# A change to a kernel

A Trainium2 kernel in raw Bass. Each change is traced through the code before it is run; then its result is given, and at the end why.

## The inputs

From the reference program:

~~~python
kernel_name = 'mk_xattn_ffn_d1_seqx_r4_aa7a8a'
~~~

The reference program's inputs, by name, type and shape:

~~~text
x: float32 [4, 512, 512]
ctx_2048: float32 [4, 512, 512]
L0_xattn_ln_w: float32 [512]
L0_xattn_ln_b: float32 [512]
L0_xattn_wq: float32 [2048, 512]
L0_xattn_wq_scale: float32 []
L0_xattn_q_in_scale: float32 [512]
L0_xattn_wqx: float32 [2048, 512]
L0_xattn_wqx_scale: float32 []
L0_xattn_qx_in_scale: float32 [512]
L0_xattn_wk: float32 [1024, 512]
L0_xattn_wk_scale: float32 []
L0_xattn_k_in_scale: float32 [512]
L0_xattn_wv: float32 [1024, 512]
L0_xattn_wv_scale: float32 []
L0_xattn_v_in_scale: float32 [512]
L0_xattn_w_kv_x: float32 [2048, 512]
L0_xattn_qln_w: float32 [128]
L0_xattn_qln_b: float32 [128]
L0_xattn_kln_w: float32 [128]
L0_xattn_kln_b: float32 [128]
L0_xattn_qxln_w: float32 [128]
L0_xattn_qxln_b: float32 [128]
L0_xattn_kxln_w: float32 [128]
L0_xattn_kxln_b: float32 [128]
L0_xattn_wproj: float32 [512, 4096]
L0_xattn_proj_w_scale: float32 []
L0_xattn_proj_in_scale: float32 []
L0_xattn_proj_smooth: float32 [4096]
L0_ffn_wq_gate: int32 [1408, 512]
L0_ffn_s_gate: float32 [1408]
L0_ffn_wq_up: int32 [1408, 512]
L0_ffn_s_up: float32 [1408]
L0_ffn_wq_down: int32 [512, 1408]
L0_ffn_s_down: float32 [512]
~~~

## The kernel

This version passes the check below. Parts that the changes do not touch are left out, as marked.

~~~python
from contextlib import ExitStack
import numpy as np
import concourse.bass as bass
from concourse import mybir
F32 = mybir.dt.float32
BF16 = mybir.dt.bfloat16
I16 = mybir.dt.int16
I32 = mybir.dt.int32
ALU = mybir.AluOpType
ACT = mybir.ActivationFunctionType
AX_X = mybir.AxisListType.X
P = 128
B, T, DM = 4, 512, 512
NTOK = B * T
G, D = 8, 128
HPG = 2
NH = G * HPG
CH = DM // P
TT = T // P
HID = 1408
HC = HID // P
SETS = 4
GW = 8 * D
HEADS = 2 * HPG
UNITS = HEADS * TT
TILES = 2 * TT
EPS = 1e-5
FP8_MAX = 448.0
EXPONENT = 0x7F80
# ... lines 30 to 35 stand in the diff
                  ("smooth", NH * 2), ("s_gate", HC), ("s_up", HC), ("proj_in", 1), ("proj_w", 1)):
    COLS[_name] = (sum(n for _, n in COLS.values()), _n)
NCOLS = sum(n for _, n in COLS.values())
def block_kernel(nc, x, ctx_t, w_group, w_proj, w_gate, w_up, w_down, cols, s_down, out):
    x_tiles = x.rearrange("(b t p) d -> b p t d", b=B, p=P)
    out_tiles = out.rearrange("(b t p) d -> b t p d", b=B, p=P)
    ctx_chunks = ctx_t.rearrange("(c p) t -> c p t", p=P)
    wg_chunks = w_group.rearrange("g (c p) n -> g c p n", p=P)
    heads_dram = nc.dram_tensor("quantised_heads", (B, G, P, HEADS * T), BF16, kind="Internal").ap()
    stack = ExitStack()
    with stack:
        def sb(name, shape, dt):
            return stack.enter_context(nc.sbuf_tensor(name, shape, dt))
        def psum(name):
            return stack.enter_context(nc.psum_tensor(name, [P, 512], F32))
        def sem(name):
# ... lines 52 to 61 stand in the diff
        pscale = sb("pscale", [P, 1], F32)
        centre = sb("centre", [P, 8], F32)
        minus_half = sb("minus_half", [P, 8], F32)
        stats = sb("stats", [P, TT, 6], F32)
        moments = sb("moments", [P, TT, 2], F32)
        spread = sb("spread", [P, TT], F32)
        rstd = sb("rstd", [P, TT], F32)
        w_sum = sb("w_sum", [P, 8], F32)
        w_mean = sb("w_mean", [P, 8], F32)
        neg_max = sb("neg_max", [P, 4], F32)
        p_sum = sb("p_sum", [P, 4], F32)
# ... lines 73 to 90 left out
        def c_(name, i=0, n=1):
            at = COLS[name][0] + i
            return col[:, at:at + n]
        carve = Carve(wide)
        xq = carve([SETS, CH, NTOK], BF16)
        ctx_hi = carve([CH, NTOK], BF16)
        ctx_lo = carve([CH, NTOK], BF16)
        PART, PAR = CH * GW, 2 * CH * GW
        w_bf = carve([2 * PAR], BF16)
        carve = Carve(wide)
        wp = carve([G * HEADS, DM], BF16)
        wgu = carve([CH, 2 * HID], BF16)
        wd = carve([HC, DM], BF16)
        stage = carve([2, 4096], F32)
        h_hi = carve([HC, T], BF16)
        h_lo = carve([HC, T], BF16)
        zt_hi = carve([CH, T], BF16)
        zt_lo = carve([CH, T], BF16)
        carve = Carve(stage.rearrange("p a b -> p (a b)").bitcast(BF16))
        silu = carve([2, T], F32)
        hid = carve([2, T], F32)
        scaled = carve([2, DM], F32)
        carve = Carve(local)
# ... lines 114 to 124 stand in the diff
        v_hi = carve([2, 2, TT, D], BF16)
        v_lo = carve([2, 2, TT, D], BF16)
        pt_hi = carve([2, TT, T], BF16)
        pt_lo = carve([2, TT, T], BF16)
        heads = carve([HEADS, T], BF16)
        y = carve([2, T], BF16)
        mag = carve([T], BF16)
        summed = carve([T], BF16)
# ... lines 133 to 136 left out
        p_norm = carve([2, T], F32)
        carve = Carve(local)
        heads_in = carve([G, HEADS, T], BF16)
        x1 = carve([2 * TT * DM], F32)
        x_res = carve([TT, DM], F32)
        z3 = carve([TT, DM], F32)
        y_out = carve([2, DM], F32)
        sdown = carve([DM], F32)
        ps_s = [psum(f"ps_s{i}") for i in range(2)]
        ps_pt = [psum(f"ps_pt{i}") for i in range(2)]
        ps_pj = [psum(f"ps_pj{i}") for i in range(2)]
# ... lines 148 to 153 stand in the diff
        ident_zero = sem("ident_zero")
        ones_set = sem("ones_set")
        const_ready = sem("const_ready")
        scales_ready = sem("scales_ready")
        x_loaded = sem("x_loaded")
        ctx_loaded = sem("ctx_loaded")
        ctx_hi_done = sem("ctx_hi_done")
        ctx_lo_done = sem("ctx_lo_done")
        ln_step = sem("ln_step")
        ln_var = sem("ln_var")
# ... lines 164 to 170 stand in the diff
        w_loaded = sem("w_loaded")
        w_step = sem("w_step")
        w_centred = sem("w_centred")
        w_scaled = sem("w_scaled")
        w_hi_done = sem("w_hi_done")
        w_ready = sem("w_ready")
# ... lines 177 to 179 left out
        vlo_done = sem("vlo_done")
# ... lines 181 to 194 left out
        ptlo_done = sem("ptlo_done")
        pv_done = sem("pv_done")
        y_done = sem("y_done")
        heads_done = sem("heads_done")
        heads_stored = sem("heads_stored")
# ... lines 200 to 218 left out
        out_stored = [sem(f"out_stored{i}") for i in range(2)]
        LN_STEPS = 2 * TT
        QUANT_STEPS = 4
        N_STAGE, PROJ_PIECES, GATE_UP_PIECES = 10, 4, 4
        SLOTS = B * UNITS
# ... lines 224 to 231 stand in the diff
        STAGE_SLOTS = [SLOTS - UNITS + 2 + 3 * n for n in range(PROJ_PIECES)]
        CONVERT_LAG = 6
        def slots(last):
            return range(SLOTS + (TAIL if last else 0))
        def unit_at(slot, lag, first):
            u = slot - lag
            return [u] if u < SLOTS and (u >= 0 or not first) else []
        def head_at(slot, lag, first):
            u = slot - lag - (TT - 1)
            return [u // TT] if u % TT == 0 and u < SLOTS and (u >= 0 or not first) else []
        def tile_at(slot, lag, first, last):
            k, odd = divmod(slot - lag - 1, 2)
            n = GROUP_TILES - TILES if last else GROUP_TILES
            return [k] if not odd and k < n and (k >= 0 or not first) else []
        def prep_at(slot, lag, last):
            return [c for c in range(CH) if PREP_FIRST + PREP_STEP * c + lag == slot and not last]
        def tile_place(k):
            return (k // TILES + 1) % 2, k % TILES
        def stage_pieces(wp_d, wg_d, wu_d, wd_d):
# ... lines 251 to 254 left out
            for k, src in enumerate((wg_d, wu_d)):
                v = src.rearrange("(c p) n -> p c n", p=P)
# ... lines 257 to 260 left out
            pieces.append((v[:, 6:HC], wd[:, 6:HC], -128.0))
            return pieces
# ... lines 263 to 278 stand in the diff
                src, dst, _ = pieces[n]
                if n >= 2:
                    sp.wait_ge(stage_done, n - 1)
                rows, width = src.shape[1], src.shape[2]
                view = stage[:, n % 2, 0:rows * width].bitcast(src.dtype)
                sp.dma_start(view.rearrange("p (r w) -> p r w", w=width), src).then_inc(stage_loaded[n % 2], 16)
            pieces = stage_pieces(w_proj, w_gate, w_up, w_down)
# ... lines 286 to 294 stand in the diff
                            dst = heads_dram[H // HEADS % B, bass.ds(g + H // GROUP_HEADS, 1)]
                            sp.dma_start(dst.rearrange("o p n -> (o p) n"), heads.rearrange("p h t -> p (h t)"))\
                                .then_inc(heads_stored, 16)
                    if last and slot in STAGE_SLOTS:
                        if slot == STAGE_SLOTS[0]:
                            sp.wait_ge(proj_done, GROUP_TILES * G)
                        stage_load(STAGE_SLOTS.index(slot))
            group(0, True, False)
            with sp.Fori(1, G - 1) as g:
                group(g, False, False)
            group(G - 1, False, True)
            sp.wait_ge(heads_done, B * HEADS * G)
            sp.dma_start(sdown[:], s_down).then_inc(sdown_in, 16)
            sp.wait_ge(heads_stored, 16 * (B * G + FREE))
            sp.dma_start(heads_in.rearrange("p g h t -> p g (h t)"),
                         heads_dram[0].rearrange("g p n -> p g n")).then_inc(heads_back, 16)
            sp.dma_start(x_res[:], x_tiles[0]).then_inc(x_back, 16)
            for n in range(PROJ_PIECES, N_STAGE):
                stage_load(n)
            def store(b, tt):
                sp.wait_ge(out_ready, TT * b + tt + 1)
                dst = out_tiles[b, tt] if isinstance(b, int) else out_tiles[bass.ds(b, 1), tt].rearrange("o p d -> (o p) d")
                sp.dma_start(dst, y_out[:, tt % 2]).then_inc(out_stored[tt % 2], 16)
            with sp.Fori(1, B) as b:
                sp.wait_ge(pj_done, TT * b)
                sp.dma_start(heads_in.rearrange("p g h t -> p g (h t)"),
                             heads_dram[bass.ds(b, 1)].rearrange("o g p n -> p (o g) n")).then_inc(heads_back, 16)
                sp.wait_ge(x1_done, TT * b)
                sp.dma_start(x_res[:], x_tiles[bass.ds(b, 1)].rearrange("o p t d -> (o p) t d")).then_inc(x_back, 16)
                for tt in range(TT):
                    store(b - 1, tt)
            for tt in range(TT):
                store(B - 1, tt)
            for stored in out_stored:
                sp.wait_ge(stored, 16 * (B * TT // 2 + FREE))
# ... lines 330 to 349 stand in the diff
                dst = ps_pj[i % 2]
                if half == 0 and not (isinstance(t, int) and t < 2):
                    pe.wait_ge(qn_done, t - 1)
                cross = i >= TT
                jobs = []
                if not cross:
                    jobs.append((0, 256, [(xq[:, 0, c, tok], c, part) for c in range(CH) for part in range(2)]))
                    jobs.append((256, 128, [(xq[:, 2, c, tok], c, part) for c in range(CH) for part in range(2)]))
                    jobs.append((384, 128, [(xq[:, 3, c, tok], c, part) for c in range(CH) for part in range(2)]))
                else:
                    jobs.append((0, 256, [(xq[:, 1, c, tok], c, part) for c in range(CH) for part in range(2)]))
                    jobs.append((256, 256, [(ctx_hi[:, c, tok], c, part) for c in range(CH) for part in range(2)] +
                                           [(ctx_lo[:, c, tok], c, 0) for c in range(CH)]))
                for at, n, terms in (jobs[:1] if half == 0 else jobs[1:]):
                    for k, (lhs, c, part) in enumerate(terms):
                        last = mm(dst[:, at:at + n], lhs, w_at(par, part, c, cross * 512 + at, n),
# ... lines 366 to 368 left out
            def turn_qk(i, t):
                pe.wait_ge(qn_done, t + 1)
                pe.wait_ge(full_done, t)
# ... lines 372 to 378 stand in the diff
                for half in range(2):
                    project(0, i, half, 0, i)
                if i >= 1:
                    turn_qk(i - 1, i - 1)
            turn_qk(TILES - 1, TILES - 1)
            def group(g, first, last):
                for slot in slots(last):
                    for u in unit_at(slot, 0, first):
                        b, head, qt = u // UNITS, u // TT % HEADS, u % TT
                        cross, hh = head // HPG, head % HPG
                        if u % (UNITS // 2) == 0:
                            pe.wait_ge(qklo_done, TILES * (B * g + b) + TT * (1 + cross))
                        if not first or u >= 2:
                            pe.wait_ge(exp_done, SLOTS * g + u - 1)
                        qs = slice(qt * P, (qt + 1) * P)
                        q_h, q_l = qk_hi[:, b % 2, cross, hh, qs], qk_lo[:, b % 2, cross, hh, qs]
                        k_h, k_l = qk_hi[:, b % 2, cross, 2], qk_lo[:, b % 2, cross, 2]
# ... lines 396 to 401 stand in the diff
                            pe.wait_ge(ptlo_done, SLOTS * g + u - 1)
                        for tc in range(TT):
                            last_tr = tr(ps_pt[u % 2][:, tc * P:(tc + 1) * P], p_norm[:, u % 2, tc * P:(tc + 1) * P],
                                         ident[:])
# ... lines 406 to 430 stand in the diff
                group(g, False, False)
            group(G - 1, False, True)
            def out_projection(b):
                pe.wait_ge(heads_back, 16 * (b + 1))
                for tt in range(TT):
                    if tt >= 2:
                        pe.wait_ge(x1_done, TT * b + tt - 1)
                    for f in range(G * HEADS):
                        last = mm(ps_s[tt % 2][:], heads_in[:, f // HEADS, f % HEADS, tt * P:(tt + 1) * P], wp[:, f],
# ... lines 440 to 446 stand in the diff
                    for c in range(CH):
                        last = tr(ps_pt[tt % 2][:, c * P:(c + 1) * P], z3[:, tt, c * P:(c + 1) * P], ident[:])
# ... lines 449 to 477 left out
            with pe.Fori(1, B) as b:
# ... lines 479 to 482 left out
            down(B - 1, False)
        @block.scalar
        def _(act):
            a = nc.scalar.activation
            act.sem_inc(y_done, FREE)
# ... lines 488 to 508 stand in the diff
                a(sq[:], ps_pj[i % 2][:, 0:3 * D], ACT.Square).then_inc(sq_done, 1)
            def v_part(b, i, t):
                a(v_hi[:, b % 2, i // TT, i % TT], ps_pj[i % 2][:, 3 * D:4 * D], ACT.Copy).then_inc(vhi_done, 1)
            def qk_part(b, i, t):
                act.wait_ge(qt_done, t + 1)
                act.wait_ge(qklo_done, t)
                cross, ts = i // TT, slice((i % TT) * P, (i % TT + 1) * P)
                w, bias = qscaled[:, 2 * cross:2 * cross + 1], qscaled[:, 2 * cross + 1:2 * cross + 2]
                kw, kb = ("kxln_w", "kxln_b") if cross else ("kln_w", "kln_b")
# ... lines 518 to 521 left out
                a(qk_full[:, 2 * D:3 * D], k_in, ACT.Identity, bias=c_(kb), scale=c_(kw)).then_inc(full_done, 1)
            act.wait_ge(xq_done, B * CH)
# ... lines 524 to 529 left out
            def convert(n):
                src, dst, offset = stage_pieces(w_proj, w_gate, w_up, w_down)[n]
                act.wait_ge(stage_loaded[n % 2], 16 * (n // 2 + 1))
                rows, width = src.shape[1], src.shape[2]
                raw = stage[:, n % 2, 0:rows * width].bitcast(src.dtype).rearrange("p (r w) -> p r w", w=width)
                a(dst, raw, ACT.Copy, bias=offset).then_inc(stage_done, 1)
            def group(g, first, last):
                for slot in slots(last):
                    for u in unit_at(slot, EXP_LAG, first):
                        act.wait_ge(max_done, SLOTS * g + u + 1)
                        if not first or u >= 2:
                            act.wait_ge(norm_done, SLOTS * g + u - 1)
                        a(p_exp[:, u % 2], ps_s[u % 2][:], ACT.Exp, bias=neg_max[:, u % 4:u % 4 + 1],
                          accum_out=p_sum[:, u % 4:u % 4 + 1]).then_inc(exp_done, 1)
                    for k in tile_at(slot, SQ_LAG, first, last):
                        b, i = tile_place(k)
                        t = GROUP_TILES * g + TILES + k
                        squares(i, t)
# ... lines 548 to 553 stand in the diff
                        if qt == 0 and (not first or H >= 2):
                            act.wait_ge(pv_done, GROUP_HEADS * g + H - 1)
                        a(pt_hi[:, H % 2, :, qt * P:(qt + 1) * P], ps_pt[u % 2].rearrange("p (c t) -> p c t", c=TT),
# ... lines 557 to 569 stand in the diff
            with act.Fori(1, G - 1) as g:
                group(g, False, False)
# ... lines 572 to 574 left out
            def finish(b):
                for tt in range(TT):
                    act.wait_ge(z3t_done, TT * b + tt + 1)
                    a(zt_hi[:, :, tt * P:(tt + 1) * P], ps_pt[tt % 2].rearrange("p (c t) -> p c t", c=CH), ACT.Copy)\
                        .then_inc(zthi_done, 1)
                def h_part(m):
                    act.wait_ge(hid_done, HC * b + m + 1)
                    a(h_hi[:, m], hid[:, m % 2], ACT.Copy).then_inc(hhi_done, 1)
                for m in range(HC):
# ... lines 584 to 586 left out
                    a(silu[:, m % 2], ps_pj[m % 2][:], ACT.Silu, scale=c_("s_gate", m)).then_inc(silu_done, 1)
# ... lines 588 to 590 left out
            with act.Fori(0, B) as b:
                finish(b)
        @block.gpsimd
        def _(pool):
# ... lines 595 to 597 left out
                                    pattern=[[-1, P]], channel_multiplier=1).then_inc(const_ready, 1)
            nc.gpsimd.memset(minus_half[:], -0.5).then_inc(const_ready, 1)
# ... lines 600 to 622 stand in the diff
            def qk_rest(b, i, t):
                pool.wait_ge(full_done, t + 1)
                cross, ts = i // TT, slice((i % TT) * P, (i % TT + 1) * P)
                tt_(qk_lo[:, b % 2, cross, :, ts], qk_full[:].rearrange("p (h t) -> p h t", h=3),
                    qk_hi[:, b % 2, cross, :, ts], ALU.subtract).then_inc(qklo_done, 1)
            for i in range(TILES):
# ... lines 629 to 631 left out
            qk_rest(0, TILES - 1, TILES - 1)
            def group(g, first, last):
                for slot in slots(last):
                    for k in tile_at(slot, REST_LAG, first, last):
                        qk_rest(*tile_place(k), GROUP_TILES * g + TILES + k)
                    for u in unit_at(slot, EXP_LAG, first):
                        pool.wait_ge(rsum_done, SLOTS * g + u + 1)
                        if not first or u >= 2:
                            pool.wait_ge(pt_done, SLOTS * g + u - 1)
                        tt_(p_norm[:, u % 2], p_exp[:, u % 2], r_sum[:, u % 4:u % 4 + 1].to_broadcast([P, T]), ALU.mult)\
                            .then_inc(norm_done, 1)
# ... lines 643 to 649 stand in the diff
            with pool.Fori(1, G - 1) as g:
                group(g, False, False)
            group(G - 1, False, True)
            with pool.Fori(0, B) as b:
                power(2 * B + b)
                for m in range(HC):
                    pool.wait_ge(hhi_done, HC * b + m + 1)
                    tt_(h_lo[:, m], hid[:, m % 2], h_hi[:, m], ALU.subtract).then_inc(hlo_done, 1)
# ... lines 658 to 669 stand in the diff
                v.tensor_scalar(qscaled[:, k:k + 1], c_(name), float(D) ** -0.5, None, ALU.mult)
# ... lines 671 to 705 stand in the diff
                dve.wait_ge(quant_step, at + 1)
                v.tensor_scalar(magnitude.bitcast(I16), val.bitcast(I16), EXPONENT, None, ALU.bitwise_and)\
                    .then_inc(quant_step, 1)
                dve.wait_ge(quant_step, at + 2)
                v.tensor_scalar(magnitude, magnitude, MIN_BINADE, KEEP4, ALU.max, ALU.mult).then_inc(quant_step, 1)
                dve.wait_ge(quant_step, at + 3)
                v.tensor_tensor(total, val, magnitude, ALU.add).then_inc(quant_step, 1)
                dve.wait_ge(quant_step, at + 4)
                if free:
                    free()
                shape = dst.shape
                if len(shape) == 3:
# ... lines 718 to 749 stand in the diff
                    .then_inc(red_done, 1)
                dve.wait_ge(red_done, t + 1)
                v.tensor_scalar(head_var[:, i % 2, 0:3], sq_sum[:, i % 2, 0:3], 1.0 / D, EPS, ALU.mult, ALU.add)\
                    .then_inc(var_done, 1)
            def v_rest(b, i, t):
                dve.wait_ge(vhi_done, t + 1)
                v.tensor_tensor(v_lo[:, b % 2, i // TT, i % TT], ps_pj[i % 2][:, 3 * D:4 * D],
                                v_hi[:, b % 2, i // TT, i % TT], ALU.subtract).then_inc(vlo_done, 1)
            def head_norm(i, t):
                dve.wait_ge(rstd_done, t + 1)
                if not isinstance(t, int) or t >= 2:
                    dve.wait_ge(qt_done, t - 1)
                v.tensor_tensor(qn[:, i % 2].rearrange("p (h d) -> p h d", h=3),
                                ps_pj[i % 2][:, 0:3 * D].rearrange("p (h d) -> p h d", h=3),
                                head_rstd[:, i % 2, 0:3].unsqueeze(2).to_broadcast([P, 3, D]), ALU.mult)\
                    .then_inc(qn_done, 1)
            for i in range(TILES):
                head_variance(i, i)
                v_rest(0, i, i)
# ... lines 769 to 774 stand in the diff
                        dst = slice(qt * P, (qt + 1) * P)
                        v.tensor_tensor(pt_lo[:, H % 2, :, dst], ps_pt[u % 2].rearrange("p (c t) -> p c t", c=TT),
                                        pt_hi[:, H % 2, :, dst], ALU.subtract).then_inc(ptlo_done, 1)
                    for u in unit_at(slot, 0, first):
                        dve.wait_ge(s_done, SLOTS * g + u + 1)
                        v.tensor_reduce(neg_max[:, u % 4:u % 4 + 1], ps_s[u % 2][:], AX_X, ALU.max, negate=True)\
                            .then_inc(max_done, 1)
# ... lines 782 to 797 stand in the diff
                        def stored():
# ... lines 799 to 804 stand in the diff
            group(G - 1, False, True)
            def x1_at(b, tt):
                if isinstance(b, int):
                    at = (b % 2) * TT * DM + tt * DM
                    return x1[:, at:at + DM]
                return x1[:, bass.ds((b % 2) * (TT * DM) + tt * DM, DM)]
            def residual(b):
# ... lines 812 to 817 left out
                dve.sem_inc(waited_dve, 1)
                layer_norm(2 * B + b, lambda tt: x1_at(b, tt), z3)
            def output(b):
                for tt in range(TT):
                    dve.wait_ge(down_done, TT * b + tt + 1)
                    v.tensor_tensor(scaled[:, tt % 2], ps_s[tt % 2][:], sdown[:], ALU.mult).then_inc(scaled_done, 1)
                    dve.wait_ge(scaled_done, TT * b + tt + 1)
                    dve.wait_ge(out_stored[tt % 2], 16 * (TT // 2 * b + tt // 2 + FREE))
                    v.tensor_tensor(y_out[:, tt % 2], scaled[:, tt % 2], x1_at(b, tt), ALU.add).then_inc(out_ready, 1)
            def hidden(b):
                for tt in range(TT):
                    dve.wait_ge(zthi_done, TT * b + tt + 1)
                    dst = slice(tt * P, (tt + 1) * P)
                    v.tensor_tensor(zt_lo[:, :, dst], ps_pt[tt % 2].rearrange("p (c t) -> p c t", c=CH), zt_hi[:, :, dst],
                                    ALU.subtract).then_inc(ztlo_done, 1)
                for m in range(HC):
# ... lines 834 to 837 left out
                    v.scalar_tensor_tensor(hid[:, m % 2], ps_up[m % 2][:], c_("s_up", m), silu[:, m % 2],
                                           ALU.mult, ALU.mult).then_inc(hid_done, 1)
# ... lines 840 to 847 left out
def kernel(**inputs):
# ... lines 849 to 861 left out
    def column(v):
# ... lines 863 to 891 left out
~~~

## The check

Each version is built for the chip and then run in the instruction-level simulator with its race detector on. The run must end, and the outputs must be finite and agree with the reference within bounds. A version can fail by a data race, a semaphore race, a deadlock, NaN or inf, wrong values, a read of memory that it has not written, or a refusal by the build. The simulator fills memory that was never written with NaN and refuses most reads of bytes that still belong to an earlier tile.

## Change 1, to the kernel above

~~~diff
--- before.py
+++ after.py
@@ -30,6 +30,8 @@
 MIN_BINADE = 2.0 ** -6
 KEEP4 = 24.0
 FREE = 1
+W_FREE = 2
+Z_FREE = 2 * 2
 COLS = {}
 for _name, _n in (("ln_w", CH), ("ln_b", CH), ("in_scale", SETS * CH), ("w_scale", SETS), ("qln_w", 1), ("qln_b", 1),
                   ("qxln_w", 1), ("qxln_b", 1), ("kln_w", 1), ("kln_b", 1), ("kxln_w", 1), ("kxln_b", 1),
@@ -52,10 +54,9 @@
             return stack.enter_context(nc.semaphore(name))
         wide = sb("wide", [P, 65536], BF16)
         local = sb("local", [P, 35840], BF16)
-        w_raw = sb("w_raw", [P, GW], F32)
+        w_raw = sb("w_raw", [P, 2 * GW], F32)
         ident = sb("ident", [P, P], F32)
         col = sb("col", [P, NCOLS], F32)
-        rscale = sb("rscale", [P, SETS * CH], F32)
         wscale = sb("wscale", [P, CH * 8], F32)
         rsmooth = sb("rsmooth", [P, NH * 2], F32)
         qscaled = sb("qscaled", [P, 4], F32)
@@ -114,11 +115,13 @@
         x_in = carve([2, TT, DM], F32)
         z1 = carve([TT, DM], F32)
         z2 = carve([TT, DM], F32)
-        ln_t = carve([2, T], F32)
         y4 = carve([2, SETS * T], BF16)
         mag4 = carve([SETS * T], BF16)
         sum4 = carve([SETS * T], BF16)
         ctx_raw = carve([NTOK], F32)
+        rscale = carve([SETS * CH], F32)
+        ln_scale = carve([SETS * CH], F32)
+        ln_bias = carve([SETS * CH], F32)
         carve = Carve(local)
         qk_hi = carve([2, 2, 3, T], BF16)
         qk_lo = carve([2, 2, 3, T], BF16)
@@ -148,6 +151,8 @@
         ps_qt = psum("ps_qt")
         ps_o = psum("ps_o")
         ps_up = [ps_qt, ps_o]
+        def raw(c):
+            return w_raw[:, bass.ds((c % 2) * GW, GW)]
         waited_act = sem("waited_act")
         waited_dve = sem("waited_dve")
         cols_in = sem("cols_in")
@@ -164,7 +169,6 @@
         ln_rstd = sem("ln_rstd")
         ln_z = sem("ln_z")
         zt_done = sem("zt_done")
-        lnt_done = sem("lnt_done")
         y4_done = sem("y4_done")
         quant_step = sem("quant_step")
         xq_done = sem("xq_done")
@@ -224,8 +228,8 @@
         GROUP_TILES = B * TILES
         GROUP_HEADS = B * HEADS
         EXP_LAG, TURN_LAG, SPLIT_LAG = 1, 3, 4
-        PV_LAG, Y_LAG, QUANT_LAG, STORE_LAG = 5, 6, 7, 8
-        SQ_LAG, VAR_LAG, QN_LAG, QT_LAG, QK_LAG, REST_LAG = 1, 2, 3, 4, 5, 6
+        PV_LAG, Y_LAG, QUANT_LAG, STORE_LAG = 5, 8, 9, 10
+        SQ_LAG, VAR_LAG, QN_LAG, QT_LAG, QK_LAG, REST_LAG = 1, 1, 2, 3, 4, 5
         PREP_FIRST, PREP_STEP = 4, 10
         CENTRE_LAG, SCALE_LAG, HI_LAG, LO_LAG = 1, 3, 5, 6
         TAIL = 4 + STORE_LAG
@@ -263,16 +267,16 @@
         block = stack.enter_context(nc.Block())
         @block.sync
         def _(sp):
-            for first in (x_loaded, heads_stored, *out_stored):
+            for first in (heads_stored, *out_stored):
                 sp.sem_inc(first, 16 * FREE)
             sp.dma_start(col[:], cols).then_inc(cols_in, 16)
             with sp.Fori(0, B) as b:
-                sp.wait_ge(x_loaded, 16 * (b + FREE))
+                sp.wait_ge(ln_z, 2 * b - 3 + Z_FREE)
                 x_dst = local[:, bass.ds((b % 2) * (2 * TT * DM), 2 * TT * DM)].bitcast(F32)
                 sp.dma_start(x_dst.rearrange("p (t d) -> p t d", t=TT),
                              x_tiles[bass.ds(b, 1)].rearrange("o p t d -> (o p) t d")).then_inc(x_loaded, 16)
-                sp.wait_ge(w_ready, b + FREE)
-                sp.dma_start(w_raw[:], wg_chunks[0, bass.ds(b, 1)].rearrange("o p n -> (o p) n")).then_inc(w_loaded, 16)
+                sp.wait_ge(w_ready, b - 1 + W_FREE)
+                sp.dma_start(raw(b), wg_chunks[0, bass.ds(b, 1)].rearrange("o p n -> (o p) n")).then_inc(w_loaded, 16)
                 sp.wait_ge(ctx_lo_done, b + FREE)
                 sp.dma_start(ctx_raw[:], ctx_chunks[bass.ds(b, 1)].rearrange("o p t -> (o p) t")).then_inc(ctx_loaded, 16)
             def stage_load(n):
@@ -286,9 +290,9 @@
             def group(g, first, last):
                 for slot in slots(last):
                     for c in prep_at(slot, -PREP_FIRST, last):
-                        sp.wait_ge(w_ready, CH * g + CH + c + FREE)
+                        sp.wait_ge(w_ready, CH * g + CH + c - 1 + W_FREE)
                         src = wg_chunks[bass.ds(g + 1, 1), c].rearrange("o p n -> (o p) n")
-                        sp.dma_start(w_raw[:], src).then_inc(w_loaded, 16)
+                        sp.dma_start(raw(c), src).then_inc(w_loaded, 16)
                     for H in head_at(slot, STORE_LAG, first):
                         if H % HEADS == HEADS - 1:
                             sp.wait_ge(heads_done, GROUP_HEADS * g + H + 1)
@@ -330,20 +334,18 @@
         @block.tensor
         def _(pe):
             mm, tr = nc.tensor.matmul, nc.tensor.transpose
-            pe.sem_inc(zt_done, FREE)
             pe.wait_ge(const_ready, 1)
             with pe.Fori(0, B) as b:
-                pe.wait_ge(ln_z, 2 * b + 2)
+                pe.wait_ge(ln_z, 2 * b + 2 + Z_FREE)
                 for c in range(CH):
                     if c >= 2:
-                        pe.wait_ge(lnt_done, CH * b + c - 1)
+                        pe.wait_ge(y4_done, CH * b + c - 1)
                     for tt in range(TT):
                         last = tr(ps_pt[c % 2][:, tt * P:(tt + 1) * P], z2[:, tt, c * P:(c + 1) * P], ident[:])
                     last.then_inc(zt_done, 1)
             def w_at(par, part, c, at, n):
                 start = part * PART + c * GW + at
-                return w_bf[:, bass.ds(par * PAR + start, n)] if not isinstance(par, int) else \
-                    w_bf[:, par * PAR + start:par * PAR + start + n]
+                return w_bf[:, bass.ds(par * PAR, PAR)][:, start:start + n]
             def project(b, i, half, par, t):
                 c0 = i % TT
                 tok = slice(b * T + c0 * P, b * T + (c0 + 1) * P)
@@ -372,7 +374,7 @@
                 for h in range(3):
                     last = tr(ps_qt[:, h * D:(h + 1) * D], qn[:, i % 2, h * D:(h + 1) * D], ident[:])
                 last.then_inc(qt_done, 1)
-            pe.wait_ge(w_ready, CH + FREE)
+            pe.wait_ge(w_ready, CH + W_FREE)
             pe.wait_ge(xq_done, B * CH)
             pe.wait_ge(ctx_lo_done, CH + FREE)
             for i in range(TILES):
@@ -396,6 +398,20 @@
                         mm(ps_s[u % 2][:], q_h, k_h, start=True, stop=False)
                         mm(ps_s[u % 2][:], q_h, k_l, start=False, stop=False)
                         mm(ps_s[u % 2][:], q_l, k_h, start=False, stop=True).then_inc(s_done, 1)
+                    for u in unit_at(slot, PV_LAG + TT - 1, first):
+                        H, tc = u // TT, u % TT
+                        b, head = H // HEADS, H % HEADS
+                        cross = head // HPG
+                        if tc == 0:
+                            pe.wait_ge(ptlo_done, SLOTS * g + TT * (H + 1))
+                            pe.wait_ge(y_done, GROUP_HEADS * g + H + FREE)
+                        vh, vl = v_hi[:, b % 2, cross, tc], v_lo[:, b % 2, cross, tc]
+                        ph, pl = pt_hi[:, H % 2, tc], pt_lo[:, H % 2, tc]
+                        mm(ps_o[:], vh, ph, start=(tc == 0), stop=False)
+                        mm(ps_o[:], vh, pl, start=False, stop=False)
+                        last_mm = mm(ps_o[:], vl, ph, start=False, stop=(tc == TT - 1))
+                        if tc == TT - 1:
+                            last_mm.then_inc(pv_done, 1)
                     for u in unit_at(slot, TURN_LAG, first):
                         pe.wait_ge(norm_done, SLOTS * g + u + 1)
                         if not first or u >= 2:
@@ -406,25 +422,11 @@
                         last_tr.then_inc(pt_done, 1)
                     for k in tile_at(slot, QT_LAG, first, last):
                         turn_qk(tile_place(k)[1], GROUP_TILES * g + TILES + k)
-                    for H in head_at(slot, PV_LAG, first):
-                        b, head = H // HEADS, H % HEADS
-                        cross = head // HPG
-                        pe.wait_ge(ptlo_done, SLOTS * g + TT * (H + 1))
-                        pe.wait_ge(y_done, GROUP_HEADS * g + H + FREE)
-                        if head % HPG == 0:
-                            pe.wait_ge(vlo_done, TILES * (B * g + b) + TT * (1 + cross))
-                        for tc in range(TT):
-                            vh, vl = v_hi[:, b % 2, cross, tc], v_lo[:, b % 2, cross, tc]
-                            ph, pl = pt_hi[:, H % 2, tc], pt_lo[:, H % 2, tc]
-                            mm(ps_o[:], vh, ph, start=(tc == 0), stop=False)
-                            mm(ps_o[:], vh, pl, start=False, stop=False)
-                            last_mm = mm(ps_o[:], vl, ph, start=False, stop=(tc == TT - 1))
-                        last_mm.then_inc(pv_done, 1)
                     k, half = slot // 2, slot % 2
                     if k < (GROUP_TILES - TILES if last else GROUP_TILES):
                         b, i = k // TILES, k % TILES
                         if k == GROUP_TILES - TILES and half == 0:
-                            pe.wait_ge(w_ready, CH * g + 2 * CH + FREE)
+                            pe.wait_ge(w_ready, CH * g + 2 * CH + W_FREE)
                         project((b + 1) % B, i, half, (g + 1) % 2 if b == B - 1 else g % 2, GROUP_TILES * g + TILES + k)
             group(0, True, False)
             with pe.Fori(1, G - 1) as g:
@@ -440,7 +442,7 @@
                                   start=(f == 0), stop=(f == G * HEADS - 1))
                     last.then_inc(pj_done, 1)
             def turn_z(b):
-                pe.wait_ge(ln_z, 2 * B + b + 1)
+                pe.wait_ge(ln_z, 2 * B + b + 1 + Z_FREE)
                 for tt in range(TT):
                     if tt >= 2:
                         pe.wait_ge(ztlo_done, TT * b + tt - 1)
@@ -488,21 +490,25 @@
             def weight_hi(par, c, count):
                 act.wait_ge(w_scaled, count)
                 act.sem_inc(waited_act, 1)
-                a(w_bf[:, bass.ds(par * PAR + c * GW, GW)], w_raw[:], ACT.Copy).then_inc(w_hi_done, 1)
+                a(w_bf[:, bass.ds(par * PAR + c * GW, GW)], raw(c), ACT.Copy).then_inc(w_hi_done, 1)
             act.wait_ge(scales_ready, 1)
             with act.Fori(0, B) as b:
                 for c in range(CH):
-                    act.wait_ge(lnt_done, CH * b + c + 1)
+                    act.wait_ge(zt_done, CH * b + c + 1)
                     if c >= 2:
                         act.wait_ge(xq_done, CH * b + c - 1)
                     for s in range(SETS):
-                        last = a(y4[:, c % 2, s * T:(s + 1) * T], ln_t[:, c % 2], ACT.Copy,
-                                 scale=rscale[:, s * CH + c:s * CH + c + 1])
+                        k = s * CH + c
+                        last = a(y4[:, c % 2, s * T:(s + 1) * T], ps_pt[c % 2][:], ACT.Identity,
+                                 scale=ln_scale[:, k:k + 1], bias=ln_bias[:, k:k + 1])
                     last.then_inc(y4_done, 1)
-                weight_hi(0, b, b + 1)
-                act.wait_ge(ctx_loaded, 16 * (b + 1))
-                act.sem_inc(waited_act, 1)
-                a(ctx_hi[:, bass.ds(b, 1)].rearrange("p o t -> p (o t)"), ctx_raw[:], ACT.Copy).then_inc(ctx_hi_done, 1)
+                    if c == 1:
+                        act.wait_ge(ctx_loaded, 16 * (b + 1))
+                        act.sem_inc(waited_act, 1)
+                        a(ctx_hi[:, bass.ds(b, 1)].rearrange("p o t -> p (o t)"), ctx_raw[:], ACT.Copy)\
+                            .then_inc(ctx_hi_done, 1)
+                    if c == 2:
+                        weight_hi(0, b, b + 1)
             def squares(i, t):
                 act.wait_ge(proj_done, t + 1)
                 act.wait_ge(red_done, t)
@@ -548,6 +554,13 @@
                         v_part(b, i, t)
                     for k in tile_at(slot, QK_LAG, first, last):
                         qk_part(*tile_place(k), GROUP_TILES * g + TILES + k)
+                    for H in head_at(slot, Y_LAG, first):
+                        act.wait_ge(pv_done, GROUP_HEADS * g + H + 1)
+                        if not first or H >= 2:
+                            act.wait_ge(heads_done, GROUP_HEADS * g + H - 1)
+                        act.sem_inc(waited_act, 1)
+                        column = HEADS * (g + H // GROUP_HEADS) + H % HEADS
+                        a(y[:, H % 2], ps_o[:], ACT.Copy, scale=rsmooth[:, bass.ds(column, 1)]).then_inc(y_done, 1)
                     for u in unit_at(slot, TURN_LAG, first):
                         H, qt = u // TT, u % TT
                         act.wait_ge(pt_done, SLOTS * g + u + 1)
@@ -557,13 +570,6 @@
                           ACT.Copy).then_inc(pthi_done, 1)
                     for c in prep_at(slot, HI_LAG, last):
                         weight_hi((g + 1) % 2, c, CH * g + CH + c + 1)
-                    for H in head_at(slot, Y_LAG, first):
-                        act.wait_ge(pv_done, GROUP_HEADS * g + H + 1)
-                        if not first or H >= 2:
-                            act.wait_ge(heads_done, GROUP_HEADS * g + H - 1)
-                        act.sem_inc(waited_act, 1)
-                        column = HEADS * (g + H // GROUP_HEADS) + H % HEADS
-                        a(y[:, H % 2], ps_o[:], ACT.Copy, scale=rsmooth[:, bass.ds(column, 1)]).then_inc(y_done, 1)
                     if last and slot - CONVERT_LAG in STAGE_SLOTS:
                         convert(STAGE_SLOTS.index(slot - CONVERT_LAG))
             group(0, True, False)
@@ -600,23 +606,38 @@
             tt_ = nc.gpsimd.tensor_tensor
             def spread_cols(v):
                 return v.unsqueeze(2).to_broadcast([P, 8, D])
-            w3 = w_raw[:].rearrange("p (k d) -> p k d", k=8)
-            def weight_centre(count):
+            def by_head(c):
+                return raw(c).rearrange("p (k d) -> p k d", k=8)
+            def weight_centre(c, count):
                 pool.wait_ge(w_step, 2 * count)
-                tt_(w3, w3, spread_cols(w_mean[:]), ALU.subtract).then_inc(w_centred, 1)
+                tt_(by_head(c), by_head(c), spread_cols(w_mean[:]), ALU.subtract).then_inc(w_centred, 1)
             def weight_scale(c, count):
                 pool.wait_ge(w_centred, count)
-                tt_(w3, w3, spread_cols(wscale[:, bass.ds(8 * c, 8)]), ALU.mult).then_inc(w_scaled, 1)
+                tt_(by_head(c), by_head(c), spread_cols(wscale[:, bass.ds(8 * c, 8)]), ALU.mult).then_inc(w_scaled, 1)
             def power(n):
                 pool.wait_ge(ln_var, n + 1)
                 tt_(rstd[:], spread[:], minus_half[:, 0:TT], ALU.pow).then_inc(ln_rstd, 1)
             pool.wait_ge(const_ready, 2)
             pool.wait_ge(scales_ready, 1)
-            with pool.Fori(0, B) as b:
-                power(2 * b)
-                power(2 * b + 1)
-                weight_centre(b + 1)
+            power(0)
+            power(1)
+            def prepare_weights(b):
+                weight_centre(b, b + 1)
                 weight_scale(b, b + 1)
+            def rests(b):
+                pool.wait_ge(w_hi_done, b + 1)
+                tt_(w_bf[:, bass.ds(b * GW + PART, GW)], raw(b), w_bf[:, bass.ds(b * GW, GW)], ALU.subtract)\
+                    .then_inc(w_ready, 1)
+                pool.wait_ge(ctx_hi_done, b + 1)
+                tt_(ctx_lo[:, bass.ds(b, 1)].rearrange("p o t -> p (o t)"), ctx_raw[:],
+                    ctx_hi[:, bass.ds(b, 1)].rearrange("p o t -> p (o t)"), ALU.subtract).then_inc(ctx_lo_done, 1)
+            with pool.Fori(0, B - 1) as b:
+                power(2 * b + 2)
+                prepare_weights(b)
+                power(2 * b + 3)
+                rests(b)
+            prepare_weights(B - 1)
+            rests(B - 1)
             def head_power(i, t):
                 pool.wait_ge(var_done, t + 1)
                 tt_(head_rstd[:, i % 2, 0:3], head_var[:, i % 2, 0:3], minus_half[:, 0:3], ALU.pow).then_inc(rstd_done, 1)
@@ -643,7 +664,7 @@
                     for k in tile_at(slot, VAR_LAG, first, last):
                         head_power(tile_place(k)[1], GROUP_TILES * g + TILES + k)
                     for c in prep_at(slot, CENTRE_LAG, last):
-                        weight_centre(CH * g + CH + c + 1)
+                        weight_centre(c, CH * g + CH + c + 1)
                     for c in prep_at(slot, SCALE_LAG, last):
                         weight_scale(c, CH * g + CH + c + 1)
             group(0, True, False)
@@ -658,12 +679,13 @@
         @block.vector
         def _(dve):
             v = nc.vector
-            dve.sem_inc(w_ready, FREE)
+            dve.sem_inc(w_ready, W_FREE)
+            dve.sem_inc(ln_z, Z_FREE)
             dve.sem_inc(ctx_lo_done, FREE)
             v.memset(centre[:], 1.0 / D).then_inc(ones_set, 1)
             dve.wait_ge(ones_set, 1)
             dve.wait_ge(cols_in, 16)
-            v.reciprocal(rscale[:], c_("in_scale", 0, SETS * CH))
+            v.reciprocal(rscale, c_("in_scale", 0, SETS * CH)).then_inc(ones_set, 1)
             v.reciprocal(rsmooth[:], c_("smooth", 0, NH * 2))
             v.tensor_tensor(pscale[:], c_("proj_in"), c_("proj_w"), ALU.mult)
             for k, name in enumerate(("qln_w", "qln_b", "qxln_w", "qxln_b")):
@@ -671,35 +693,46 @@
             v.memset(centre[:, 3:4], 0.0)
             v.memset(centre[:, 7:8], 0.0)
             v.memset(wscale[:], 1.0).then_inc(ones_set, 1)
-            dve.wait_ge(ones_set, 2)
+            dve.wait_ge(ones_set, 3)
+            for s in range(SETS):
+                sets = slice(s * CH, (s + 1) * CH)
+                v.tensor_tensor(ln_scale[:, sets], c_("ln_w", 0, CH), rscale[:, sets], ALU.mult)
+                v.tensor_tensor(ln_bias[:, sets], c_("ln_b", 0, CH), rscale[:, sets], ALU.mult)
             for k, s in ((0, 0), (1, 0), (2, 2), (3, 3), (4, 1), (5, 1)):
-                last = v.tensor_scalar(wscale[:].rearrange("p (c k) -> p c k", k=8)[:, :, k], c_("in_scale", s * CH, CH), c_("w_scale", s), None, ALU.mult)
+                last = v.tensor_scalar(wscale[:].rearrange("p (c k) -> p c k", k=8)[:, :, k], c_("in_scale", s * CH, CH),
+                                       c_("w_scale", s), None, ALU.mult)
             last.then_inc(scales_ready, 1)
             dve.wait_ge(scales_ready, 1)
-            def weight_sums(count):
+            def weight_sums(c, count):
                 dve.wait_ge(w_loaded, 16 * count)
-                v.tensor_reduce(w_sum[:], w_raw[:].rearrange("p (k d) -> p k d", k=8), AX_X, ALU.add).then_inc(w_step, 1)
+                v.tensor_reduce(w_sum[:], raw(c).rearrange("p (k d) -> p k d", k=8), AX_X, ALU.add).then_inc(w_step, 1)
                 dve.wait_ge(w_step, 2 * count - 1)
                 v.tensor_tensor(w_mean[:], w_sum[:], centre[:], ALU.mult).then_inc(w_step, 1)
             def weight_lo(par, c, count):
                 dve.wait_ge(w_hi_done, count)
                 hi = w_bf[:, bass.ds(par * PAR + c * GW, GW)]
                 lo = w_bf[:, bass.ds(par * PAR + c * GW + PART, GW)]
-                v.tensor_tensor(lo, w_raw[:], hi, ALU.subtract).then_inc(w_ready, 1)
-            def layer_norm(n, src, dst):
+                v.tensor_tensor(lo, raw(c), hi, ALU.subtract).then_inc(w_ready, 1)
+            def ln_stats(src):
                 for tt in range(TT):
                     v.bn_stats(stats[:, tt], src(tt)).then_inc(ln_step, 1)
+            def ln_variance(n):
                 dve.wait_ge(ln_step, LN_STEPS * n + TT)
                 dve.sem_inc(waited_dve, 1)
                 for tt in range(TT):
                     v.bn_aggr(moments[:, tt], stats[:, tt]).then_inc(ln_step, 1)
                 dve.wait_ge(ln_step, LN_STEPS * (n + 1))
                 v.tensor_scalar(spread[:], moments[:, :, 1], EPS, None, ALU.add).then_inc(ln_var, 1)
+            def ln_apply(n, src, dst):
                 dve.wait_ge(ln_rstd, n + 1)
                 for tt in range(TT):
                     last = v.tensor_scalar(dst[:, tt], src(tt), moments[:, tt, 0:1], rstd[:, tt:tt + 1],
                                            ALU.subtract, ALU.mult)
                 last.then_inc(ln_z, 1)
+            def layer_norm(n, src, dst):
+                ln_stats(src)
+                ln_variance(n)
+                ln_apply(n, src, dst)
             def quantise(n, dst, val, magnitude, total, signal, free=None):
                 at = QUANT_STEPS * n
                 v.tensor_scalar(val, val, FP8_MAX, -FP8_MAX, ALU.min, ALU.max).then_inc(quant_step, 1)
@@ -718,32 +751,39 @@
                     total = total.rearrange("p (s t) -> p s t", t=shape[2])
                     magnitude = magnitude.rearrange("p (s t) -> p s t", t=shape[2])
                 v.tensor_tensor(dst, total, magnitude, ALU.subtract).then_inc(signal, 1)
-            with dve.Fori(0, B) as b:
-                dve.wait_ge(x_loaded, 16 * (b + 1 + FREE))
+            def x_at(b):
+                xb = local[:, bass.ds((b % 2) * (2 * TT * DM), 2 * TT * DM)].bitcast(F32)
+                return lambda tt: xb[:, tt * DM:(tt + 1) * DM]
+            def z1_at(tt):
+                return z1[:, tt]
+            def quantise_chunk(b, c):
+                dve.wait_ge(y4_done, CH * b + c + 1)
+                quantise(CH * b + c, xq[:, :, c, bass.ds(b * T, T)], y4[:, c % 2], mag4, sum4, xq_done)
+            dve.wait_ge(x_loaded, 16)
+            layer_norm(0, x_at(0), z1)
+            dve.wait_ge(ln_z, 1 + Z_FREE)
+            layer_norm(1, z1_at, z2)
+            with dve.Fori(0, B - 1) as b:
+                weight_sums(b, b + 1)
+                n = 2 * b + 2
+                dve.wait_ge(x_loaded, 16 * (b + 2))
                 dve.sem_inc(waited_dve, 1)
-                xb = local[:, bass.ds((b % 2) * (2 * TT * DM), 2 * TT * DM)].bitcast(F32)
-                layer_norm(2 * b, lambda tt: xb[:, tt * DM:(tt + 1) * DM], z1)
-                dve.wait_ge(ln_z, 2 * b + 1)
-                dve.wait_ge(zt_done, CH * b + FREE)
+                ln_stats(x_at(b + 1))
+                quantise_chunk(b, 0)
+                ln_variance(n)
+                quantise_chunk(b, 1)
+                ln_apply(n, x_at(b + 1), z1)
+                dve.wait_ge(ln_z, n + 1 + Z_FREE)
                 dve.sem_inc(waited_dve, 1)
-                layer_norm(2 * b + 1, lambda tt: z1[:, tt], z2)
-                def quantise_chunk(c):
-                    dve.wait_ge(y4_done, CH * b + c + 1)
-                    quantise(CH * b + c, xq[:, :, c, bass.ds(b * T, T)], y4[:, c % 2], mag4, sum4, xq_done)
-                for c in range(CH):
-                    dve.wait_ge(zt_done, CH * b + c + 1 + FREE)
-                    if c >= 2:
-                        dve.wait_ge(y4_done, CH * b + c - 1)
-                    v.tensor_scalar(ln_t[:, c % 2], ps_pt[c % 2][:], c_("ln_w", c), c_("ln_b", c), ALU.mult, ALU.add)\
-                        .then_inc(lnt_done, 1)
-                    if c >= 1:
-                        quantise_chunk(c - 1)
-                quantise_chunk(CH - 1)
-                weight_sums(b + 1)
-                weight_lo(0, b, b + 1)
-                dve.wait_ge(ctx_hi_done, b + 1)
-                v.tensor_tensor(ctx_lo[:, bass.ds(b, 1)].rearrange("p o t -> p (o t)"), ctx_raw[:],
-                                ctx_hi[:, bass.ds(b, 1)].rearrange("p o t -> p (o t)"), ALU.subtract).then_inc(ctx_lo_done, 1)
+                ln_stats(z1_at)
+                quantise_chunk(b, 2)
+                ln_variance(n + 1)
+                quantise_chunk(b, 3)
+                dve.wait_ge(zt_done, CH * (b + 1))
+                ln_apply(n + 1, z1_at, z2)
+            weight_sums(B - 1, B)
+            for c in range(CH):
+                quantise_chunk(B - 1, c)
             def head_variance(i, t):
                 dve.wait_ge(sq_done, t + 1)
                 v.tensor_reduce(sq_sum[:, i % 2, 0:3], sq[:].rearrange("p (h d) -> p h d", h=3), AX_X, ALU.add)\
@@ -769,6 +809,10 @@
                 head_norm(i, i)
             def group(g, first, last):
                 for slot in slots(last):
+                    for k in tile_at(slot, QN_LAG, first, last):
+                        b, i = tile_place(k)
+                        v_rest(b, i, GROUP_TILES * g + TILES + k)
+                        head_norm(i, GROUP_TILES * g + TILES + k)
                     for u in unit_at(slot, SPLIT_LAG, first):
                         H, qt = u // TT, u % TT
                         dve.wait_ge(pthi_done, SLOTS * g + u + 1)
@@ -782,16 +826,6 @@
                     for u in unit_at(slot, EXP_LAG, first):
                         dve.wait_ge(exp_done, SLOTS * g + u + 1)
                         v.reciprocal(r_sum[:, u % 4:u % 4 + 1], p_sum[:, u % 4:u % 4 + 1]).then_inc(rsum_done, 1)
-                    for k in tile_at(slot, QN_LAG, first, last):
-                        head_norm(tile_place(k)[1], GROUP_TILES * g + TILES + k)
-                    for k in tile_at(slot, VAR_LAG, first, last):
-                        b, i = tile_place(k)
-                        head_variance(i, GROUP_TILES * g + TILES + k)
-                        v_rest(b, i, GROUP_TILES * g + TILES + k)
-                    for c in prep_at(slot, 0, last):
-                        weight_sums(CH * g + CH + c + 1)
-                    for c in prep_at(slot, LO_LAG, last):
-                        weight_lo((g + 1) % 2, c, CH * g + CH + c + 1)
                     for H in head_at(slot, QUANT_LAG, first):
                         head = H % HEADS
                         dve.wait_ge(y_done, GROUP_HEADS * g + H + 1 + FREE)
@@ -799,6 +833,12 @@
                             if head == 0:
                                 dve.wait_ge(heads_stored, 16 * (B * g + H // HEADS + FREE))
                         quantise(B * CH + GROUP_HEADS * g + H, heads[:, head], y[:, H % 2], mag, summed, heads_done, stored)
+                    for c in prep_at(slot, 0, last):
+                        weight_sums(c, CH * g + CH + c + 1)
+                    for c in prep_at(slot, LO_LAG, last):
+                        weight_lo((g + 1) % 2, c, CH * g + CH + c + 1)
+                    for k in tile_at(slot, VAR_LAG, first, last):
+                        head_variance(tile_place(k)[1], GROUP_TILES * g + TILES + k)
             group(0, True, False)
             with dve.Fori(1, G - 1) as g:
                 group(g, False, False)
~~~

### Trace

1. Hunks in order.
 - Constants: `W_FREE = 2` and `Z_FREE = 4` are added.
 - SBUF: `w_raw` doubles to `[P, 2 * GW]`. `rscale` moves into `local`, `ln_t` leaves, and `ln_scale` and `ln_bias` arrive there.
 - `raw(c)` picks one half of `w_raw`; `lnt_done` goes.
 - Lags: Y 8, QUANT 9, STORE 10; VAR 1, QN 2, QT 3, QK 4, REST 5.
 - Sync: `x_loaded` loses its credit. The x load waits on `ln_z`, and the weight loads wait on `w_ready` one chunk earlier.
 - Tensor: `zt_done` credit removed, the `w_at` slice rewritten, PV spread over four slots, and the `vlo_done` wait dropped.
 - Scalar: the LN affine is read from `ps_pt`, and Y is placed before the turn copy.
 - GpSimd: prologue weights and the low parts `w_bf` and `ctx_lo`.
 - Vector: new scale setup, split layer norm, pipelined prologue, reordered group.

2. Space in `local`, in BF16 elements: `x_in` 8192, `z1` 4096, `z2` 4096, `y4` 4096, `mag4` and `sum4` 2048 each, `ctx_raw` 4096, and three scale arrays of 32 each. The sum is 28768, under 35840.
 For SBUF, `wide` is 131072 bytes, `local` 71680, `w_raw` 8192, `ident` 512, `col` 92 * 4 = 368, `wscale` 128 and `rsmooth` 128, which is 212080. The printed small tensors from `qscaled` to `p_sum` add 340, giving 212420 of about 212,800. Lines 73 to 90 are left out, so the total cannot be closed. It is tight, but no printed line exceeds it.

3. `w_at`: the inner start is `part * PART + c * GW + at`, at most 4096 + 3072 + 768, and `par * PAR` is applied once by the outer slice. The address is the one from before.

4. PV spreading. TT = 4, so unit u runs at slot u + 8 and head H occupies slots 4H+8 to 4H+11. Y runs at slot 4H+11, quantise at 4H+12, store at 4H+13. Can the next head overwrite `ps_o`? It waits `y_done` at `tc == 0`, and Y of H-1 is at slot 4H+7. Can `pt_hi` be overwritten early? The turn copy of H, at slot 4H+3, waits `pv_done` for head H-2, whose last matmul is at slot 4H+3 ahead of the turn on the tensor queue. Both are ordered, with no cycle. The last group has slots up to 77; head 15 stores at slot 73.

5. Is `v_lo` still ordered without `vlo_done`? For batch b, cross 1, the last tile k = 8b-1 gets `v_rest` on Vector at slot 16b+1. PV waits `ptlo_done` of the whole head, incremented by Vector at slot 16b+15 for head 4b+2. The Trainium skill describes VectorE's queue as strict FIFO, so the later split stands behind the `v_lo` write. Overwriting: `v_part` for k = 8b+4 runs at slot 16b+10, after PV of head 4b-1 ends at slot 16b+7, and it sits behind `proj_done`. Closed.

6. Tile chain for tile k: projection at slots 2k and 2k+1, squares and variance at 2k+2, norm at 2k+3, turn at 2k+4, qk at 2k+5, rest at 2k+6. Does any wait point forward? `project` waits `qn_done` of k-2, slot 2k-1. `qk_part` waits `qklo_done` of k-1, slot 2k+4. Scores for head 4b+2, at slot 16b+8, need k = 8b-1, done at slot 16b+4. Variance comes last in the Vector slot and waits on squares in the same Scalar slot, which need only tensor slot 2k+1. No deadlock appears.

7. New scale arrays: `rscale` increments `ones_set`, Vector waits for 3 before forming `ln_scale` and `ln_bias`, and `scales_ready` follows on the same queue before Scalar reads. `ps_pt[c % 2]` reuse waits `y4_done` c-1. For the next batch, `z2` must be applied, which follows `quantise_chunk(b, 3)` and hence every Scalar read. `z2` overwrite waits `zt_done` 4(b+1). These close.

8. Weight loads. `sp.wait_ge(w_ready, b - 1 + W_FREE)` asks for 1, 2, 3, 4 at b = 0 to 3, with an initial credit of 2. At b = 0 the DMA into `raw(0)` is issued. At b = 1 the earlier waits are `ln_z` ≥ 3, met by the credit 4, and `w_ready` ≥ 2, met by the credit; `ctx_lo_done` ≥ 2, which does need work, stands after the weight load. Nothing therefore makes the first load land before the second is issued. Both carry `.then_inc(w_loaded, 16)`. `weight_sums(0, 1)` waits `w_loaded` ≥ 16. Could increments of load 1 help reach 16? Each DMA supplies sixteen separate +1 writes, and the Trainium skill, in DMA: Bandwidth & Descriptors, says a shared semaphore can reach its threshold before the earlier transfer has fully landed when two DMAs are in flight. The wait can be met by different increments. The old count `b + FREE` kept a single load outstanding.

9. x loads, met earlier still. The old `sp.wait_ge(x_loaded, 16 * (b + FREE))` held each load until its predecessor had landed. The new wait is `ln_z` ≥ 2b+1: 1 at b = 0 and 3 at b = 1, both covered by the credit of 4. Between the two x loads stand only `w_ready` ≥ 1 and `ctx_lo_done` ≥ 1, also credits. So x loads 0 and 1 can be in flight on `x_loaded` together, while Vector does `dve.wait_ge(x_loaded, 16)` and then `layer_norm(0, x_at(0), z1)`. Eight increments from each would satisfy it. Does another wait restore the order? None does: Vector has only this one. The two destinations are different halves of `x_in` in `local`, so the double buffer is sound in space but not in its semaphore.

10. Contrast inside the kernel: `stage_loaded[n % 2]` and `out_stored[tt % 2]` hold one semaphore per slot, while `x_loaded` and `w_loaded` are single. The same overlap recurs in groups, where chunk n needs only chunk n-2 ready.

11. Ranking: the ambiguous waits on `x_loaded` and `w_loaded` are permitted from the first two Sync trips and are met before any group work. A stale read would be their consequence, but the wait itself is the first fault. The SBUF total remains an open, lesser risk. The forecast is a semaphore race.

Verdict before the run: it fails with a semaphore race (chance of passing: 8 in 100).

### Result

The version failed with a semaphore race.

~~~text
SemaphoreRace: DVE (I-11432) waits for semaphore $107 x_loaded >= 16, which can be met by SP (I-80) (incremented it to 16) and also by SP (I-80) (incremented it to 32): on hardware the wait may pass after either.
~~~

## Trying a fix

Step 9 found this fault: the single DMA line I-80 raises x_loaded to 16 for x load 0 and to 32 for load 1, and DVE's I-11432 waits for 16. Step 8 names the same slip on w_loaded, which recurs in the groups. Each next load needs its predecessor landed.

~~~diff
--- before.py
+++ after.py
@@ -280,4 +280,6 @@
                 sp.wait_ge(ctx_lo_done, b + FREE)
                 sp.dma_start(ctx_raw[:], ctx_chunks[bass.ds(b, 1)].rearrange("o p t -> (o p) t")).then_inc(ctx_loaded, 16)
+                sp.wait_ge(x_loaded, 16 * (b + 1))
+                sp.wait_ge(w_loaded, 16 * (b + 1))
             def stage_load(n):
                 src, dst, _ = pieces[n]
@@ -292,4 +294,5 @@
                     for c in prep_at(slot, -PREP_FIRST, last):
                         sp.wait_ge(w_ready, CH * g + CH + c - 1 + W_FREE)
+                        sp.wait_ge(w_loaded, 16 * (CH * g + CH + c))
                         src = wg_chunks[bass.ds(g + 1, 1), c].rearrange("o p n -> (o p) n")
                         sp.dma_start(raw(c), src).then_inc(w_loaded, 16)
~~~

Every later increment of x_loaded or w_loaded is now ordered after the increments that earlier waits counted. Both halves of each buffer stay in use, since the added waits ask only for landing, not for the consumer. They wait for loads already issued, so they close no cycle, and no space changes. The remaining risk is a second fault in the reordered prologue or groups that the first one hid, such as reuse of w_mean. Chance of passing: 79 in 100.

The patched version passed the check.

The pass confirms, under the check only since the patched version was not run on a chip, that the three waits leave no unordered increment. They cure the fault. They give up overlap between successive x loads and between successive weight loads, and the end-of-trip `w_loaded` wait also holds the next x load until the current weight load lands, which is more order than x needs. No run tested the group wait alone.

## Why change 1 failed

The rule comes from the message and from the Trainium skill (DMA: Bandwidth & Descriptors): two DMAs in flight on one semaphore can meet a threshold before the first has landed. Before the change, `sp.wait_ge(x_loaded, 16 * (b + FREE))` chained the x loads, and `sp.wait_ge(w_ready, b + FREE)` kept a second weight load from starting early. A chip could normalise partly stale x; that was not run.

The trace in hindsight. The forecast was right. Step 9 decided it, with the waits 1 and 3 against a credit of 4. Step 6 says that the squares "need only tensor slot 2k+1"; they also wait on `red_done` for tile k-1, which comes from Vector's slot 2k, so its conclusion stands. Step 8's second fault, `w_loaded`, is not named by the message; the patched version removes it by chaining the loads on `w_loaded`. Step 2 left the SBUF total open on omitted lines. The version reached the simulator, so the build accepted the space. The patched version also settles under the check the PV and tile-lag doubts of steps 4 to 6.

To carry over. When a second buffer lets a load start earlier, check whether two DMAs can now be in flight on one completion semaphore, counting initial credits in every wait between the two issues. If they can, a wait for the first load's count alone is ambiguous, and separate destinations do not cure that; a wait for the full count of all the loads that can be in flight is not ambiguous.
